# A change to a kernel

A Trainium2 kernel in raw Bass. Each change is traced through the code before it is run; then its result is given, and at the end why.

## The inputs

From the reference program:

~~~python
kernel_name = 'mk_adaln_d1_jaxref_r8_563a82'
_drawn_inputs = setup_inputs
def setup_inputs(seed: int=0):
    np.random.seed(seed)
    _w = jnp.asarray
    def _L0_attn_setup():
        import jax, jax.numpy as jnp
        import numpy as np
        D_HEAD = 64
        MASK_FILL = -1000000.0
        key = jax.random.key(seed)
        ks = jax.random.split(key, 5)
        batch, seq, d_model, n_heads, d_head = (4, 256, 128, 16, D_HEAD)
        bound_qkv = float(np.sqrt(6.0 / (d_model + n_heads * d_head)))
        bound_out = float(np.sqrt(6.0 / (d_head + n_heads * d_model)))
        return {'resid': jax.random.normal(ks[0], (batch, seq, d_model), dtype=jnp.float32), 'W_Q': jax.random.uniform(ks[1], (d_model, n_heads, d_head), jnp.float32, -bound_qkv, bound_qkv), 'W_K': jax.random.uniform(ks[2], (d_model, n_heads, d_head), jnp.float32, -bound_qkv, bound_qkv), 'W_V': jax.random.uniform(ks[3], (d_model, n_heads, d_head), jnp.float32, -bound_qkv, bound_qkv), 'W_out': jax.random.uniform(ks[4], (d_head, n_heads, d_model), jnp.float32, -bound_out, bound_out), 'b_out': jnp.zeros((d_model,), dtype=jnp.float32)}
    _L0_attn_in = _L0_attn_setup()
    def _L0_ffn_setup():
        import jax, jax.numpy as jnp
        import numpy as np
        from jax import lax
        D = 128
        H = 512
        E = 8
        TOPK = 2
        key = jax.random.key(seed)
        ks = jax.random.split(key, 7)
        s = 0.02
        return {'x': jax.random.normal(ks[0], (2, 256, D), dtype=jnp.float32), 'W1': jax.random.normal(ks[1], (E, D, H), dtype=jnp.float32) * s, 'b1': jnp.zeros((E, H), dtype=jnp.float32), 'W2': jax.random.normal(ks[2], (E, H, D), dtype=jnp.float32) * s, 'b2': jnp.zeros((E, D), dtype=jnp.float32), 'Wr': jax.random.normal(ks[3], (D, E), dtype=jnp.float32) * s, 'br': jnp.zeros((E,), dtype=jnp.float32)}
    _L0_ffn_in = _L0_ffn_setup()
    _L0_c = _w((lambda *s: np.random.randn(*s).astype(np.float32) * 0.05)(16, 128))
    _L0_wmod = _w((lambda *s: np.random.randn(*s).astype(np.float32) * 0.05)(128, 6 * 128) * 128 ** (-0.5))
    _d = {'L0_attn_resid': _L0_attn_in['resid'], 'L0_attn_W_Q': _L0_attn_in['W_Q'], 'L0_attn_W_K': _L0_attn_in['W_K'], 'L0_attn_W_V': _L0_attn_in['W_V'], 'L0_attn_W_out': _L0_attn_in['W_out'], 'L0_attn_b_out': _L0_attn_in['b_out'], 'L0_ffn_W1': _L0_ffn_in['W1'], 'L0_ffn_b1': _L0_ffn_in['b1'], 'L0_ffn_W2': _L0_ffn_in['W2'], 'L0_ffn_b2': _L0_ffn_in['b2'], 'L0_ffn_Wr': _L0_ffn_in['Wr'], 'L0_ffn_br': _L0_ffn_in['br'], 'L0_c': _L0_c, 'L0_wmod': _L0_wmod}
    _x0 = _d['L0_attn_resid']
    _d['L0_attn_resid'] = jax.random.normal(jax.random.fold_in(jax.random.key(seed), 1), (16, 512, 128), dtype=_x0.dtype)
    del _x0
    return _d
def setup_inputs(seed=0):
    import zlib
    import numpy as np
    out = dict(_drawn_inputs(seed))
    spreads = {'L0_attn_b_out': (0.0, 0.338),
     'L0_ffn_b1': (0.0, 0.8),
     'L0_ffn_b2': (0.0, 0.487),
     'L0_ffn_br': (0.0, 0.46)}
    factors = {'L0_attn_W_Q': 8.0,
     'L0_attn_W_K': 8.0,
     'L0_attn_W_V': 4.134,
     'L0_attn_W_out': 4.081,
     'L0_ffn_W1': 5.97,
     'L0_ffn_W2': 5.39,
     'L0_ffn_Wr': 3.655}
    for name, (base, spread) in spreads.items():
        noise = np.random.default_rng([zlib.crc32(name.encode()), seed]).standard_normal(out[name].shape)
        drawn = base * np.exp(spread * noise) if base else spread * noise
        out[name] = jnp.asarray(drawn.astype(out[name].dtype))
    for name, factor in factors.items():
        out[name] = (out[name] * factor).astype(out[name].dtype)
    return out
~~~

## The kernel

This version passes the check below. Parts that the changes do not touch are left out, as marked.

~~~python
from contextlib import ExitStack
import concourse.bass as bass
from concourse import mybir
F32 = mybir.dt.float32
F32R = mybir.dt.float32r
ALU = mybir.AluOpType
ACT = mybir.ActivationFunctionType
AX = mybir.AxisListType
ds = bass.ds
P = 128
EPS = 1e-5
NEG = -1e30
# ... lines 13 to 16 left out
ROW_AT = {3: 0, 2: 512, 0: 896, 1: 1024}
# ... lines 18 to 27 left out
def adaln_moe_kernel(nc, resid, W_Q, W_K, W_V, W_out, b_out, W1, b1, W2, b2, Wr, br, c_in, wmod, out):
    B, S, D = resid.shape
    NH, DH = W_Q.shape[1], W_Q.shape[2]
    E, _, H = W1.shape
    NT = S // P
    NP = NH // 2
    HC = H // P
    QK = NH * DH
    SCALE = float(DH) ** -0.5
    assert D == P and S == 512 and DH == 64 and NP == 8 and E == 8 and HC == 4 and B >= 3
    with ExitStack() as ctx:
        def sb(name, shape, dt=F32, at=ctx):
            return at.enter_context(nc.sbuf_tensor(name, shape, dt))
        def sem(name):
            return ctx.enter_context(nc.semaphore(name))
        banks = ctx.enter_context(nc.psum_tensor("banks", [P, 8, 512], F32))
        q_bank, k_bank = banks[:, 0, :], banks[:, 1, :]
        s_banks = [banks[:, 2 + i, :] for i in range(4)]
        z_bank, g_bank = banks[:, 6, :], banks[:, 7, :]
        T_BANK = [g_bank, s_banks[0], z_bank, g_bank, s_banks[1]]
        S_BANK = [s_banks[0:2], s_banks[2:4], [z_bank, g_bank]]
        x_all = sb("x_all", [P, B * NT, D])
        ident = sb("ident", [P, P])
        mod_cols = sb("mod_cols", [P, 6, B])
# ... lines 52 to 54 left out
        b1_cols = sb("b1_cols", [P, E * HC])
        b2_cols = sb("b2_cols", [P, E])
        wr_sb = sb("wr_sb", [D, E])
# ... lines 58 to 62 left out
        xn = sb("xn", [P, NT, D])
# ... lines 64 to 83 left out
        with ExitStack() as pa:
            def sa(name, shape, dt=F32):
                return sb(name, shape, dt, pa)
            wq = [sa("wq_hi", [P, QK], F32R), sa("wq_lo", [P, QK], F32R)]
            wk = [sa("wk_hi", [P, QK], F32R), sa("wk_lo", [P, QK], F32R)]
            wv = [sa("wv_hi", [P, QK], F32R), sa("wv_lo", [P, QK], F32R)]
# ... lines 90 to 93 left out
            wo = [sa("wo_hi", [P, NP, D], F32R), sa("wo_lo", [P, NP, D], F32R)]
# ... lines 95 to 97 left out
            mask_w = sa("mask_w", [P, 512])
            z_hi = sa("z_hi", [P, NP, S], F32R)
            z_lo = sa("z_lo", [P, NP, S], F32R)
            v_sb = sa("v_sb", [P, NT, QK])
            probs = sa("probs", [P, 2, 2, HEAD_COLS])
        with ExitStack() as pb:
            def sbb(name, shape, dt=F32):
                return sb(name, shape, dt, pb)
            assert QK == 2 * H and H == S and H == HC * D and 2 * HEAD_COLS == 5 * H
            w1_hi = sbb("w1_hi", [P, E, H], F32R)
            w1_lo = sbb("w1_lo", [P, E, H], F32R)
            w2_hi = sbb("w2_hi", [P, E, HC, D], F32R)
            w2_lo = sbb("w2_lo", [P, E, HC, D], F32R)
            hidden = sbb("hidden", [P, 2, HC, S])
            hid_lo = sbb("hid_lo", [P, 2, HC, S], F32R)
            hid_hi = sbb("hid_hi", [P, 2, HC, S], F32R)
# ... lines 114 to 118 left out
            h_hi = sa("h_hi", [P, S], F32R)
            h_lo = sa("h_lo", [P, S], F32R)
# ... lines 121 to 124 left out
            raw_w = [v_sb[:, i, :] for i in range(3)]
            raw_wo = hidden[:, 1, 2:4, :].rearrange("p c s -> p (c s)")
            zv = probs[:, 1, :, :].rearrange("p b n -> p (b n)")
            wmod_sb = zv[:, 0:6 * D]
            c_rows = zv[0:B, 1024:1024 + D]
            b1_rows = zv[0:E * HC, 1152:1152 + P]
            b2_rows = zv[0:E, 1600:1600 + D]
# ... lines 132 to 135 left out
            silu_c = zv[:, 1408:1408 + B]
            g_sign = [hidden[:, 1, 1, 0:B], hidden[:, 1, 1, 32:32 + B]]
            g_mag = [hidden[:, 1, 1, 64:64 + B], hidden[:, 1, 1, 96:96 + B]]
            flat_w = [tuple(w[:, :] for w in pair_w) for pair_w in (wq, wk, wv)]
# ... lines 140 to 153 left out
            y_result = sa("y_result", [P, NT, D])
# ... lines 155 to 162 left out
                return tuple(w[:, e, :, :].rearrange("p c d -> p (c d)") for w in (w2_hi, w2_lo))
            def raw_of(layer, e):
                return w_raw[:, e, :]
            def expert(b, e):
                return E * b + e
            load_expert = [[sem(f"load_w{layer}_{e}") for e in range(E)] for layer in (1, 2)]
            w_hi_ok, w_split_dve = sem("w_hi_ok"), sem("w_split_dve")
            def wait_split(engine, layer, e):
                engine.wait_ge(w_split_dve, E * (layer - 1) + e + 1)
            def wait_rounded(engine, layer, e):
                engine.wait_ge(w_hi_ok, E * (layer - 1) + e + 1)
            r_stat, r_mv, r_eps, r_rstd, r_xn = (sem(f"r_{n}") for n in ("stat", "mv", "eps", "rstd", "xn"))
            r_T_ps, r_full, r_hi, r_lo = (sem(f"r_{n}") for n in ("T_ps", "full", "hi", "lo"))
            r_logit_ps, r_shift, r_exp, r_w, r_wT_ps, r_wT = (
                sem(f"r_{n}") for n in ("logit_ps", "shift", "exp", "w", "wT_ps", "wT"))
            w_written = sem("w_written")
            w_laid = [sem(f"w_laid_{e}") for e in range(E)]
            r_chain = sem("r_chain")
            hid_ps, hid, hid_hi_act, hid_hi_dve, hid_lo_ok = (
                sem(n) for n in ("hid_ps", "hid", "hid_hi_act", "hid_hi_dve", "hid_lo_ok"))
            y_ps, y_weighted, y_summed, y_gated, out_ps = (
                sem(n) for n in ("y_ps", "y_weighted", "y_summed", "y_gated", "out_ps"))
            y_out, stored = sem("y_out"), sem("stored")
# ... lines 186 to 191 stand in the diff
            pool_zero = sem("pool_zero")
            pool_const = sem("pool_const")
            c_ps, b_ps = sem("c_ps"), sem("b_ps")
            exp_c = sem("exp_c")
            dve_chain = sem("dve_chain")
            c_ok = sem("c_ok")
            silu_ok = sem("silu_ok")
            mod_ok = sem("mod_ok")
            mod_ps = sem("mod_ps")
            gates_ok = sem("gates_ok")
            b_ok = sem("b_ok")
            w_split = sem("w_split")
            first_rounded = sem("first_rounded")
            first_split = sem("first_split")
            qk_ps = sem("qk_ps")
            s_ps = sem("s_ps")
            t_ps = sem("t_ps")
            z_ps = sem("z_ps")
            v_ps = sem("v_ps")
            lnT_ps = sem("lnT_ps")
            o_ps = sem("o_ps")
            oT_ps = sem("oT_ps")
            q_hi = sem("q_hi")
# ... lines 215 to 219 left out
            h_rounded = sem("h_rounded")
# ... lines 221 to 223 left out
            k_lo = sem("k_lo")
            t_dve = sem("t_dve")
            s_masked = sem("s_masked")
            rden = sem("rden")
            z_done = sem("z_done")
            ln_stat = sem("ln_stat")
            ln_mv = sem("ln_mv")
            ln_xn = sem("ln_xn")
            h_rest = sem("h_rest")
            o_gated = sem("o_gated")
            x_mid = sem("x_mid")
            p_norm = sem("p_norm")
            ln_eps = sem("ln_eps")
            ln_rstd = sem("ln_rstd")
            with nc.Block() as block:
                @block.sync
                def _(sp):
                    def body(b, first, last):
                        if not last:
                            sp.wait_ge(x_in, 16 * b + 16)
                            sp.dma_start(x_all[:, ds((b + 1) * NT, NT), :],
                                         resid[ds(b + 1, 1)].rearrange("b (t p) d -> p (b t) d", p=P))\
                                .then_inc(x_in, 16)
# ... lines 247 to 256 stand in the diff
                    def load_second(e):
                        wait_split(sp, 1, e)
                        sp.dma_start(raw_of(2, e).rearrange("p (c d) -> p c d", c=HC),
                                     W2[e].rearrange("(c p) d -> p c d", p=P)).then_inc(load_expert[1][e], 16)
                    def lay_weights(b, first):
                        sp.wait_ge(r_wT, b + 1)
                        sp.dma_start(w_kept[ds(b, 1)].rearrange("b e (t p) -> t e (b p)", p=P), w_T[:, :])\
                            .then_inc(w_written, 16)
                        sp.wait_ge(w_written, 16 * (b + 1))
                        for e in range(E):
                            if not first:
                                sp.wait_ge(y_weighted, expert(b - 1, e) + 1)
                            sp.dma_start(w_rows[:, e, :], w_kept[ds(b, 1), e, :].rearrange("b s -> (b s)").partition_broadcast(P))\
                                .then_inc(w_laid[e], 16)
                    def store(b):
                        sp.wait_ge(y_out, b + 1)
                        sp.dma_start(out[ds(b, 1)].rearrange("b (t p) d -> p (b t) d", p=P), y_result[:, :, :])\
                            .then_inc(stored, 16)
                    load_second(0)
                    load_second(1)
                    lay_weights(0, True)
                    for e in range(2, E):
                        load_second(e)
# ... lines 280 to 284 left out
                    batches(sp, experts)
                    for half in range(2):
                        sp.wait_ge(y_out, B + half)
                        sp.dma_start(out[B - 1, half * 2 * P:(half + 1) * 2 * P].rearrange("(t p) d -> p t d", p=P),
                                     y_result[:, 2 * half:2 * half + 2, :]).then_inc(stored, 16)
                    sp.wait_ge(stored, 16 * (B + 1))
                @block.gpsimd
                def _(pool):
                    def inv_std(b):
                        wait_alone(pool, ln_mv, NT * b + NT)
                        pool.tensor_scalar(var_eps[:, :], meanvar[:, :, 1], EPS, 1.0, ALU.add, ALU.mult)\
# ... lines 296 to 298 left out
                    pool.memset(ident[:, :], 0.0).then_inc(pool_zero, 1)
                    pool.memset(mask_w[:, :], 0.0).then_inc(pool_zero, 1)
                    pool.memset(neg_half[:, :], -0.5).then_inc(pool_const, 1)
                    pool.wait_ge(pool_zero, 2)
                    pool.affine_select(out=ident[:, :], in_=ident[:, :], compare_op=ALU.not_equal, fill=1.0,
                                       base=0, pattern=[[-1, P]], channel_multiplier=1).then_inc(pool_const, 1)
                    pool.affine_select(out=mask_w[:, 384:512], in_=mask_w[:, 384:512], compare_op=ALU.is_ge,
# ... lines 306 to 310 left out
                    for half in range(2):
                        pool.dma_start(raw_wo[half * DH:(half + 1) * DH, :].rearrange("p (n d) -> p n d", n=NP),
                                       wo_v[half]).then_inc(load_w[3], 16)
# ... lines 314 to 317 left out
                    def router_inv_std(b):
                        wait_alone(pool, r_mv, NT * b + NT)
                        pool.tensor_scalar(var_eps[:, :], meanvar[:, :, 1], EPS, 1.0, ALU.add, ALU.mult).then_inc(r_eps, 1)
# ... lines 321 to 324 left out
                    def add_expert(b, e):
# ... lines 326 to 328 left out
                        pool.tensor_tensor(acc[:, :], acc[:, :], y_w[:, :], ALU.add).then_inc(y_summed, 1)
# ... lines 330 to 355 left out
                def _(pe):
# ... lines 357 to 360 left out
                    h_cols = (h_hi[:, :], h_lo[:, :])
                    def project_q(b, p):
                        pe.wait_ge(h_rest, b + 1)
                        if not isinstance(b, int) or b > 0 or p > 0:
                            pe.wait_ge(q_lo, pair(1, b, p))
                        cols = slice(p * P, (p + 1) * P)
                        split_product(q_bank, (wq[0][:, cols], wq[1][:, cols]), h_cols).then_inc(qk_ps, 1)
                    def project_k(b, p):
                        if not isinstance(b, int) or b > 0 or p > 0:
                            pe.wait_ge(k_lo, pair(1, b, p))
                        cols = slice(p * P, (p + 1) * P)
                        split_product(k_bank, (wk[0][:, cols], wk[1][:, cols]), h_cols).then_inc(qk_ps, 1)
                    def h_transposes(b):
                        pe.wait_ge(ln_xn, NT * b + NT)
                        for t in range(NT):
                            mm = pe.transpose(s_banks[3][:, t * P:(t + 1) * P], xn[:, t, :], ident[:, :])
                        mm.then_inc(lnT_ps, 1)
                    def scores(b, p, u, begin, young):
# ... lines 379 to 388 left out
                        for r in UNITS[u]:
# ... lines 390 to 392 left out
                            for q, k, start, stop in ((q_hi2, k_hi2, True, False), (q_lo2, k_hi2, False, False),
                                                      (q_hi2, k_lo2, False, True)):
                                for h in range(2):
                                    own = slice(h * DH, (h + 1) * DH)
                                    mm = pe.matmul(S_BANK[u][h][:, at:at + n], q[own, p % 2, rows],
                                                   k[own, p % 2, 0:n], start=start, stop=stop)
                        mm.then_inc(s_ps, 1)
# ... lines 400 to 404 left out
                    def transposes(b, p, u, begin, step=None):
# ... lines 406 to 415 left out
                        for h, c, r, at in T_UNITS[u]:
                            src = ROW_AT[r] + c * P
                            mm = pe.transpose(T_BANK[u][:, at:at + P], probs[:, p % 2, h, src:src + P], ident[:, :])
                        mm.then_inc(t_ps, 1)
                    def weigh_values(b, p, step=None):
# ... lines 421 to 425 left out
                        for c in range(NT):
                            for h in range(2):
                                n = S - c * P
                                hc = (2 * p + h) * DH
                                mm = pe.matmul(z_bank[h * DH:(h + 1) * DH, c * P:S], v_sb[:, c, hc:hc + DH],
                                               probs_T[:, h, KEY_AT[c]:KEY_AT[c] + n], start=(c == 0), stop=(c == NT - 1))
                        mm.then_inc(z_ps, 1)
                    def values(b, p, n, i):
                        t, half = i % 4, (i // 4) % 2
                        if i == 8:
                            pe.wait_ge(h_rest, b + 2)
                        pe.wait_ge(s_masked, pair(8, b, p) + 8)
                        toks, cols = slice(t * P, (t + 1) * P), slice(half * 512, half * 512 + 512)
                        split_product(s_banks[2 + n], (h_hi[:, toks], h_lo[:, toks]),
                                      (wv[0][:, cols], wv[1][:, cols])).then_inc(v_ps, 1)
                    def project_out(b, half, masked):
                        pe.wait_ge(z_done, pair(1, b, 4 * half + 4))
                        pe.wait_ge(s_masked, masked)
                        for p in range(4 * half, 4 * half + 4):
                            begin, end = p == 4 * half, p == 4 * half + 3
                            pe.matmul(s_banks[3], wo[0][:, p, :], z_hi[:, p, :], start=begin, stop=False)
                            pe.matmul(s_banks[3], wo[1][:, p, :], z_hi[:, p, :], start=False, stop=False)
                            mm = pe.matmul(s_banks[3], wo[0][:, p, :], z_lo[:, p, :], start=False, stop=end)
                        mm.then_inc(o_ps, 1)
                    def attention_T(b, masked):
# ... lines 451 to 453 left out
                        for t in range(NT):
                            mm = pe.transpose(s_banks[3][:, t * P:(t + 1) * P], attn_T[:, t * P:(t + 1) * P], ident[:, :])
                        mm.then_inc(oT_ps, 1)
                    def norm_T(b, bank=hT_bank):
                        pe.wait_ge(r_xn, NT * b + NT)
                        for t in range(NT):
                            mm = pe.transpose(bank[:, t * P:(t + 1) * P], xn[:, t, :], ident[:, :])
                        mm.then_inc(r_T_ps, 1)
                    def router_logits(b, bank=logit_bank):
                        pe.wait_ge(r_full, b + 1)
                        for t in range(NT):
                            mm = pe.matmul(bank[:, t * E:(t + 1) * E], hf[:, t * P:(t + 1) * P],
                                           wr_sb[:, :], start=True, stop=True)
                        mm.then_inc(r_logit_ps, 1)
                    def weights_T(b, bank=wT_bank):
                        pe.wait_ge(r_w, b + 1)
                        pe.transpose(bank[0:NT * E, 0:P], w_now[:, :, :].rearrange("p t e -> p (t e)"), ident[:, :])\
                            .then_inc(r_wT_ps, 1)
                    def first_chunk(b, e, c, begin):
                        if not begin:
                            pe.wait_ge(hid, HC * expert(b, e - 1) + c + 1)
                        cols = slice(c * P, (c + 1) * P)
                        pe.matmul(banks[:, c, :], w1_hi[:, e, cols], h_hi[:, :], start=True, stop=False)
                        pe.matmul(banks[:, c, :], w1_lo[:, e, cols], h_hi[:, :], start=False, stop=False)
                        pe.matmul(banks[:, c, :], w1_hi[:, e, cols], h_lo[:, :], start=False, stop=True)\
                            .then_inc(hid_ps, 1)
                    def first_layer(b, e):
                        if e == 0:
                            pe.wait_ge(r_lo, b + 1)
                        for c in range(HC):
                            first_chunk(b, e, c, False)
                    def second_layer(b, e, young):
# ... lines 486 to 488 left out
                        for c in range(HC):
                            pe.wait_ge(hid_lo_ok, HC * expert(b, e) + c + 1)
# ... lines 491 to 493 left out
                            mm = pe.matmul(y_bank, w2_hi[:, e, c, :], lo, start=False, stop=(c == HC - 1))
                        mm.then_inc(y_ps, 1)
                    def sum_T(b):
                        pe.wait_ge(y_gated, b + 1)
                        for t in range(NT):
                            mm = pe.transpose(out_bank[:, t * P:(t + 1) * P], acc_gated[:, t * P:(t + 1) * P],
                                              ident[:, :])
                        mm.then_inc(out_ps, 1)
                    def body(b, first, last):
                        if not first:
                            values(b - 1, NP - 1, 0, 8)
                        for p in range(NP):
# ... lines 506 to 508 left out
                            if begin:
                                pe.wait_ge(b_ok, 1)
# ... lines 511 to 533 left out
                            if has_next:
                                project_q(*nxt)
                            if begin:
                                pe.wait_ge(w_split, 2)
                            if has_next:
                                project_k(*nxt)
# ... lines 540 to 549 left out
                            if p == 4 and not first:
                                attention_T(b - 1, pair(8, b, p) + 8)
                            if p == 5 and not last:
                                pe.wait_ge(s_masked, pair(8, b, p) + 8)
                                h_transposes(b + 1)
                            if p == 5 and last:
                                pe.wait_ge(s_masked, pair(8, b, p) + 8)
                                norm_T(0, s_banks[3])
                            if p == 7 and last:
                                pe.wait_ge(s_masked, pair(8, b, p) + 8)
                                router_logits(0, s_banks[2])
                            if not begin:
                                transposes(*prev, 2, young, (b, p))
                                transposes(*prev, 3, young, (b, p))
                                transposes(*prev, 4, young, (b, p))
                            if len(now) > 2:
                                pe.wait_ge(v_done, 1)
                                values(b, p, 1, now[2])
                                pe.wait_ge(v_done, 2)
                            if now and p < 7:
                                values(b, p, 0, now[-1])
                            if p == 2 and not first:
                                project_out(b - 1, 1, pair(8, b, p) + 8)
                            if first and p == 6:
# ... lines 574 to 596 stand in the diff
                    transposes(end, NP - 1, 0, False)
                    transposes(end, NP - 1, 1, False)
                    pe.wait_ge(r_lo, 1)
                    wait_split(pe, 1, 0)
                    first_chunk(0, 0, 0, True)
                    first_chunk(0, 0, 1, True)
                    transposes(end, NP - 1, 2, False)
                    transposes(end, NP - 1, 3, False)
                    transposes(end, NP - 1, 4, False)
                    pe.wait_ge(t_act, pair(2, end, NP - 1) + 1)
                    first_chunk(0, 0, 2, True)
                    pe.wait_ge(t_dve, pair(3, end, NP - 1) + 3)
                    first_chunk(0, 0, 3, True)
                    weigh_values(end, NP - 1)
                    weights_T(0, s_banks[2])
                    wait_split(pe, 1, 1)
                    first_chunk(0, 1, 0, False)
                    first_chunk(0, 1, 1, False)
                    project_out(end, 1, pair(8, end, NP))
                    first_chunk(0, 1, 2, False)
                    first_chunk(0, 1, 3, False)
                    attention_T(end, None)
                    def experts(b, first, last):
# ... lines 620 to 648 left out
                    for t in range(NT):
                        if t % 2 == 0:
                            pe.wait_ge(half_gated, t // 2 + 2)
                        mm = pe.transpose(banks[:, 6 + t // 2, t % 2 * P:(t % 2 + 1) * P], acc_gated[:, t * P:(t + 1) * P],
                                          ident[:, :])
                        if t % 2 == 1:
                            mm.then_inc(out_ps, 1)
                @block.scalar
                def _(act):
                    def h_evac(b):
                        act.wait_ge(lnT_ps, b + 1)
                        if not isinstance(b, int) or b > 0:
                            act.wait_ge(h_rest, b)
                        act.activation(hf[:, :], s_banks[3], ACT.Identity, bias=mod_cols[:, 0, ds(b, 1)],
                                       scale=mod_cols[:, 1, ds(b, 1)]).then_inc(h_full, 1)
                    def round_q(b, p, reused):
                        act.wait_ge(qk_ps, pair(2, b, p) + 1)
                        if reused:
                            act.wait_ge(s_ps, pair(3, b, p) - 3)
                        act.activation(q_hi2[:, p % 2, :], q_bank, ACT.Copy).then_inc(q_hi, 1)
                    def round_k(b, p):
                        act.wait_ge(qk_ps, pair(2, b, p) + 2)
                        act.activation(k_hi2[:, p % 2, :], k_bank, ACT.Copy).then_inc(k_hi, 1)
# ... lines 672 to 676 left out
                    def exponentials(b, p, h, u, rows=None):
                        for i, r in enumerate(UNITS[u]):
# ... lines 679 to 684 left out
                                           accum_out=denom[:, p % 2, col:col + 1]).then_inc(p_exp, 1)
                    def round_h(b):
                        act.wait_ge(h_full, b + 1)
                        if not isinstance(b, int) or b > 0:
                            act.wait_ge(qk_ps, pair(2, b, 0))
                        act.activation(h_hi[:, :], hf[:, :], ACT.Copy).then_inc(h_rounded, 1)
                    def round_z(b, p):
                        act.wait_ge(z_ps, pair(1, b, p) + 1)
                        act.activation(z_hi[:, p, :], z_bank, ACT.Copy).then_inc(z_rounded, 1)
                    def half_out(b):
                        act.wait_ge(o_ps, 2 * b + 1)
                        if not isinstance(b, int) or b > 0:
                            act.wait_ge(o_gated, b)
                        act.activation(o_part[:, :], s_banks[3], ACT.Identity, bias=bo_gated[:, ds(b, 1)],
                                       scale=gate_cols[:, 0, ds(b, 1)]).then_inc(o_half, 1)
                    def values_out(b, n, i):
                        cols = slice((i // 4) % 2 * 512, (i // 4) % 2 * 512 + 512)
                        act.wait_ge(v_ps, 8 * b + i + 1)
                        act.activation(v_sb[:, i % 4, cols], s_banks[2 + n], ACT.Copy).then_inc(v_done, 1)
                    def round_weights(i):
                        (hi, lo), raw, load = flat_w[i], (raw_w + [raw_wo])[i], load_w[i]
                        begin = P if i < 2 else 0
                        act.wait_ge(load, 32 if i == 3 else 16)
# ... lines 708 to 726 stand in the diff
                        act.wait_ge(r_T_ps, b + 1)
                        if not isinstance(b, int) or b > 0:
                            act.wait_ge(r_lo, b)
                        else:
                            act.wait_ge(h_rest, B)
                        act.activation(hf[:, :], bank, ACT.Identity, bias=mod_cols[:, 3, ds(b, 1)],
                                       scale=mod_cols[:, 4, ds(b, 1)]).then_inc(r_full, 1)
                    def logit_exp(b):
                        act.wait_ge(r_shift, b + 1)
                        act.activation(expd[:, :, :], shifted[:, :, :], ACT.Exp).then_inc(r_exp, 1)
                    def router_round_h(b):
                        act.wait_ge(r_full, b + 1)
                        if not isinstance(b, int) or b > 0:
                            act.wait_ge(hid_ps, HC * expert(b, 0))
                        else:
                            act.wait_ge(qk_ps, 2 * NP * B)
                        act.activation(h_hi[:, :], hf[:, :], ACT.Copy).then_inc(r_hi, 1)
                    def weights_out(b, bank=wT_bank):
                        act.wait_ge(r_wT_ps, b + 1)
                        if not isinstance(b, int) or b > 0:
                            act.wait_ge(w_written, 16 * b)
                        act.activation(w_T[:, :], bank[0:NT * E, 0:P], ACT.Copy).then_inc(r_wT, 1)
                    def gate_sum(b):
# ... lines 750 to 757 left out
                    def hidden_chunk(b, e, c, young):
                        act.wait_ge(hid_ps, HC * expert(b, e) + c + 1)
                        if not young:
                            act.wait_ge(hid_lo_ok, HC * expert(b, e - 2) + c + 1)
                        act.activation(hidden[:, e % 2, c, :], banks[:, c, :], ACT.Gelu,
                                       bias=b1_cols[:, e * HC + c:e * HC + c + 1]).then_inc(hid, 1)
                    def round_chunk(b, e, c, young):
                        act.wait_ge(hid, HC * expert(b, e) + c + 1)
# ... lines 766 to 768 left out
                    def body(b, first, last):
                        for p in range(NP):
# ... lines 771 to 802 left out
                            if p == 5 and last:
                                router_h_evac(0, s_banks[3])
# ... lines 805 to 825 left out
                    weights_out(0, s_banks[2])
# ... lines 827 to 862 left out
                def _(dve):
# ... lines 864 to 871 left out
                    def ln_apply(b, tiles=range(NT)):
                        dve.wait_ge(ln_rstd, b + 1)
                        if not isinstance(b, int) or b > 0:
                            dve.wait_ge(lnT_ps, b)
                        for t in tiles:
                            dve.tensor_scalar(xn[:, t, :], x_all[:, ds(b * NT + t, 1), :].rearrange("p a d -> p (a d)"),
                                              meanvar[:, t, 0:1], rstd[:, t:t + 1], ALU.subtract, ALU.mult)\
                                .then_inc(ln_xn, 1)
                    def rest_h(b):
                        dve.wait_ge(h_rounded, b + 1)
                        dve.tensor_tensor(h_lo[:, :], hf[:, :], h_hi[:, :].bitcast(F32), ALU.subtract).then_inc(h_rest, 1)
                    def rest_q(b, p):
                        dve.wait_ge(q_hi, pair(1, b, p) + 1)
                        dve.tensor_tensor(q_lo2[:, p % 2, :], q_bank, q_hi2[:, p % 2, :].bitcast(F32),
                                          ALU.subtract).then_inc(q_lo, 1)
                    def rest_k(b, p):
                        dve.wait_ge(k_hi, pair(1, b, p) + 1)
                        dve.tensor_tensor(k_lo2[:, p % 2, :], k_bank, k_hi2[:, p % 2, :].bitcast(F32),
                                          ALU.subtract).then_inc(k_lo, 1)
                    def evac_T(b, p, u, begin):
# ... lines 892 to 894 left out
                        bank = T_BANK[u]
                        if u < 4:
                            dst, src = probs_T[:, u // 2, 0:512], bank
                        else:
                            dst, src = probs_T[:, :, 1024:1280], bank.rearrange("p (h n) -> p h n", h=2)
                        dve.tensor_copy(dst, src).then_inc(t_dve, 1)
                    def mask_and_max(b, p, h, u):
                        wait_alone(dve, s_ps, pair(3, b, p) + (2, 3, 1)[u])
                        for r in UNITS[u]:
                            at, n, col = ROW_AT[r], (r + 1) * P, ROW_IN_BANK[r]
                            dve.tensor_tensor_reduce(out=probs[:, p % 2, h, at:at + n],
                                                     in0=S_BANK[u][h][:, col:col + n],
                                                     in1=mask_w[:, 512 - n:512], scale=-SCALE, scalar=BIG,
                                                     op0=ALU.add, op1=ALU.min,
# ... lines 909 to 913 left out
                    def rest_z(b, p):
                        dve.wait_ge(z_rounded, pair(1, b, p) + 1)
                        dve.tensor_tensor(z_lo[:, p, :], z_bank, z_hi[:, p, :].bitcast(F32), ALU.subtract)\
                            .then_inc(z_done, 1)
                    def gate_attention(b):
# ... lines 919 to 922 left out
                        dve.scalar_tensor_tensor(out=attn_T[:, :], in0=s_banks[3], scalar=gate_cols[:, 0, ds(b, 1)],
                                                 in1=o_part[:, :], op0=ALU.mult, op1=ALU.add).then_inc(o_gated, 1)
                    def add_attention(b):
                        dve.wait_ge(oT_ps, b + 1)
                        xs = x_all[:, ds(b * NT, NT), :]
                        dve.tensor_tensor(xs, s_banks[3].rearrange("p (t d) -> p t d", t=NT), xs, ALU.add)\
                            .then_inc(x_mid, 1)
                    done = [0]
                    def link(ins):
                        done[0] += 1
                        ins.then_inc(dve_chain, 1)
                        dve.wait_ge(dve_chain, done[0])
# ... lines 935 to 938 left out
                    def split_weights(i):
                        (hi, lo), raw = flat_w[i], (raw_w + [raw_wo])[i]
                        begin = P if i < 2 else 0
                        dve.wait_ge(w_rounded, i + 1)
                        dve.tensor_tensor(lo[:, begin:QK], raw[:, begin:QK], hi[:, begin:QK].bitcast(F32), ALU.subtract)\
                            .then_inc(w_split, 1)
                    def split_first(i):
                        (hi, lo), raw = flat_w[i], raw_w[i]
                        dve.wait_ge(first_rounded, i + 1)
                        dve.tensor_tensor(lo[:, 0:P], raw[:, 0:P], hi[:, 0:P].bitcast(F32), ALU.subtract)\
                            .then_inc(first_split, 1)
                    def gate(g):
                        raw, sign, mag = mod_cols[:, (2, 5)[g], :], g_sign[g], g_mag[g]
                        link_alone(dve.tensor_scalar(sign, raw, 0.0, 2.0, ALU.is_ge, ALU.mult))
                        link_alone(dve.tensor_scalar(sign, sign, 1.0, None, ALU.subtract))
                        link_alone(dve.tensor_tensor(mag, raw, sign, ALU.mult))
                        dve.scalar_tensor_tensor(out=gate_cols[:, g, :], in0=mag, scalar=GATE_MIN, in1=sign,
                                                 op0=ALU.max, op1=ALU.mult).then_inc(gates_ok, 1)
                    def gate_bias():
                        dve.wait_ge(gates_ok, 1)
                        dve.wait_ge(load_kept, 48)
                        link(dve.tensor_scalar(bo_gated[:, :], gate_cols[:, 0, :], bo_col[:, :], None, ALU.mult))
                    dve.wait_ge(c_ps, 1)
                    dve.tensor_copy(c_cols, g_bank[:, 0:B]).then_inc(c_ok, 1)
                    dve.wait_ge(exp_c, 1)
                    link(dve.tensor_scalar(e1_c, e_c, 1.0, None, ALU.add))
                    link(dve.reciprocal(sig_c, e1_c))
# ... lines 966 to 986 stand in the diff
                    def router_link(b, ins):
                        links[0] += 1
                        ins.then_inc(r_chain, 1)
                        wait_alone(dve, r_chain, CHAIN * b + links[0])
                    def norm_stats(b):
                        links[0] = 0
                        if isinstance(b, int) and b == 0:
                            dve.wait_ge(x_mid, 1)
                        for t in range(NT):
                            dve.bn_stats(stats[:, t, :], tile_of(x_all, b, t)).then_inc(r_stat, 1)
                        for t in range(NT):
                            wait_alone(dve, r_stat, NT * b + t + 1)
                            dve.bn_aggr(meanvar[:, t, :], stats[:, t, :]).then_inc(r_mv, 1)
                    def norm_rows(b, tiles=range(NT)):
                        dve.wait_ge(r_rstd, b + 1)
                        if isinstance(b, int) and b == 0:
                            dve.wait_ge(lnT_ps, B)
                        for t in tiles:
                            dve.tensor_scalar(xn[:, t, :], tile_of(x_all, b, t), meanvar[:, t, 0:1], rstd[:, t:t + 1],
                                              ALU.subtract, ALU.mult).then_inc(r_xn, 1)
                    def router_rest_h(b):
                        dve.wait_ge(r_hi, b + 1)
                        dve.tensor_tensor(h_lo[:, :], hf[:, :], h_hi[:, :].bitcast(F32), ALU.subtract)\
                            .then_inc(r_lo, 1)
                    def choose(b, bank=logit_bank):
                        dve.wait_ge(r_logit_ps, b + 1)
                        router_link(b, dve.tensor_tensor(logits[:, :, :], bank.rearrange("p (t e) -> p t e", t=NT),
                                                  br_b[:, :].unsqueeze(1).broadcast_to([P, NT, E]), ALU.add))
# ... lines 1015 to 1020 left out
                    def weights(b):
                        dve.wait_ge(r_exp, b + 1)
                        router_link(b, dve.tensor_tensor(kept[:, :, :], expd[:, :, :], chosen[:, :, :], ALU.mult))
                        router_link(b, dve.tensor_reduce(w_sum[:, :], kept[:, :, :], AX.X, ALU.add))
# ... lines 1025 to 1032 left out
                    def rest_chunk(b, e, c, young):
# ... lines 1034 to 1036 left out
                        else:
                            dve.wait_ge(hid, HC * expert(b, e) + c + 1)
# ... lines 1039 to 1044 left out
                    def weigh_expert(b, e, begin):
# ... lines 1046 to 1051 left out
                        dve.scalar_tensor_tensor(out=acc[:, :] if e == 0 else y_w[:, :], in0=y_banks[e % 2],
                                                 scalar=b2_cols[:, e:e + 1], in1=w_rows[:, e, :],
                                                 op0=ALU.add, op1=ALU.mult).then_inc(y_weighted, 1)
                    def finish(b, begin):
# ... lines 1056 to 1058 left out
                        dve.tensor_tensor(y_result[:, :, :], out_bank.rearrange("p (t d) -> p t d", t=NT),
                                          x_all[:, ds(b * NT, NT), :], ALU.add).then_inc(y_out, 1)
# ... lines 1061 to 1115 left out
                    choose(0, s_banks[2][:, 0:NT * E])
# ... lines 1117 to 1126 left out
                    for c in range(HC):
# ... lines 1128 to 1130 left out
                    def experts(b, first, last):
                        for e in range(E):
# ... lines 1133 to 1135 left out
                            for c in range(HC):
# ... lines 1137 to 1159 left out
                    dve.scalar_tensor_tensor(out=acc_gated[:, :], in0=y_w[:, :], scalar=gate_cols[:, 1, B - 1:B],
                                             in1=acc_gated[:, :], op0=ALU.mult, op1=ALU.add).then_inc(half_gated, 1)
                    dve.wait_ge(y_ps, expert(B - 1, E - 1) + 1)
                    dve.wait_ge(w_laid[E - 1], 16 * B)
                    for half in range(2):
                        cols = slice(half * 2 * P, (half + 1) * 2 * P)
                        dve.scalar_tensor_tensor(out=acc[:, cols], in0=y_banks[(E - 1) % 2][:, cols],
                                                 scalar=b2_cols[:, E - 1:E], in1=w_rows[:, E - 1, cols],
                                                 op0=ALU.add, op1=ALU.mult).then_inc(half_weighed, 1)
                    dve.wait_ge(half_gated, 1)
                    for half in range(2):
                        cols = slice(half * 2 * P, (half + 1) * 2 * P)
                        dve.wait_ge(half_weighed, half + 1)
                        dve.scalar_tensor_tensor(out=acc_gated[:, cols], in0=acc[:, cols], scalar=gate_cols[:, 1, B - 1:B],
                                                 in1=acc_gated[:, cols], op0=ALU.mult, op1=ALU.add).then_inc(half_gated, 1)
                    dve.wait_ge(stored, 16 * (B - 1))
                    for half in range(2):
                        dve.wait_ge(out_ps, B + half)
                        dve.tensor_tensor(y_result[:, 2 * half:2 * half + 2, :],
                                          banks[:, 6 + half, 0:2 * P].rearrange("p (t d) -> p t d", t=2),
                                          x_all[:, (B - 1) * NT + 2 * half:(B - 1) * NT + 2 * half + 2, :], ALU.add)\
# ... lines 1181 to 1199 left out
~~~

## The check

Each version is built for the chip and then run in the instruction-level simulator with its race detector on. The run must end, and the outputs must be finite and agree with the reference within bounds. A version can fail by a data race, a semaphore race, a deadlock, NaN or inf, wrong values, a read of memory that it has not written, or a refusal by the build. The simulator fills memory that was never written with NaN and refuses most reads of bytes that still belong to an earlier tile.

## Change 1, to the kernel above

~~~diff
--- before.py
+++ after.py
@@ -186,6 +186,7 @@
             half_weighed, half_gated = sem("half_weighed"), sem("half_gated")
             load_c, load_b = sem("load_c"), sem("load_b")
             load_w = [sem(f"load_w_{n}") for n in "qkvo"]
+            load_first = [sem(f"load_first_{n}") for n in "qk"]
             w_rounded = sem("w_rounded")
             load_mod = sem("load_mod")
             load_kept = sem("load_kept")
@@ -247,10 +248,13 @@
                     sp.dma_start(c_rows, c_in).then_inc(load_c, 16)
                     sp.dma_start(x_all[:, 0:NT, :], resid[0].rearrange("(t p) d -> p t d", p=P)).then_inc(x_in, 16)
                     sp.dma_start(wmod_sb, wmod).then_inc(load_mod, 16)
-                    for dst, src, load in zip(raw_w, (W_Q, W_K, W_V), load_w):
-                        sp.dma_start(dst, src.rearrange("d h c -> d (h c)")).then_inc(load, 16)
+                    for i, src in enumerate((W_Q, W_K)):
+                        sp.dma_start(raw_w[i][:, 0:P], src.rearrange("d h c -> d (h c)")[:, 0:P]).then_inc(load_first[i], 16)
                     sp.dma_start(b1_rows, b1.rearrange("e (c p) -> (e c) p", p=P)).then_inc(load_b, 16)
                     sp.dma_start(b2_rows, b2).then_inc(load_b, 16)
+                    for i, src in enumerate((W_Q, W_K)):
+                        sp.dma_start(raw_w[i][:, P:QK], src.rearrange("d h c -> d (h c)")[:, P:QK]).then_inc(load_w[i], 16)
+                    sp.dma_start(raw_w[2], W_V.rearrange("d h c -> d (h c)")).then_inc(load_w[2], 16)
                     batches(sp, body)
                     for e in range(E):
                         sp.dma_start(raw_of(1, e), W1[e]).then_inc(load_expert[0][e], 16)
@@ -574,23 +578,41 @@
                                 pe.wait_ge(w_split, 4)
                             if p == 6:
                                 project_out(b, 0, pair(8, b, p) + 8)
+                    def keep_busy(n):
+                        for _ in range(n):
+                            pe.matmul(z_bank[:, 0:P], ident[:, :], mask_w[:, 384:512], start=True, stop=True)
                     pe.wait_ge(pool_const, 3)
                     pe.wait_ge(load_c, 16)
                     pe.transpose(g_bank[:, 0:B], c_rows, ident[0:B, 0:B]).then_inc(c_ps, 1)
                     pe.wait_ge(silu_ok, 1)
                     pe.wait_ge(load_mod, 16)
-                    for j in range(6):
-                        mm = pe.matmul(s_banks[0][:, j * B:(j + 1) * B], wmod_sb[:, j * D:(j + 1) * D], silu_c,
-                                       start=True, stop=True)
-                    mm.then_inc(mod_ps, 1)
-                    h_transposes(0)
+                    def modulation(bank, js):
+                        for j in js:
+                            mm = pe.matmul(bank[:, j * B:(j + 1) * B], wmod_sb[:, j * D:(j + 1) * D], silu_c,
+                                           start=True, stop=True)
+                        mm.then_inc(mod_ps, 1)
+                    modulation(s_banks[0], (0, 1))
+                    modulation(s_banks[1], (2, 3))
+                    for t in range(NT):
+                        pe.wait_ge(ln_xn, t + 1)
+                        mm = pe.transpose(s_banks[3][:, t * P:(t + 1) * P], xn[:, t, :], ident[:, :])
+                    mm.then_inc(lnT_ps, 1)
+                    modulation(s_banks[1], (4, 5))
+                    keep_busy(2)
+                    pe.wait_ge(h_rounded, 1)
                     pe.wait_ge(first_split, 1)
-                    project_q(0, 0)
+                    pe.matmul(q_bank, wq[0][:, 0:P], h_hi[:, :], start=True, stop=False)
+                    pe.matmul(q_bank, wq[1][:, 0:P], h_hi[:, :], start=False, stop=False)
                     pe.wait_ge(first_split, 2)
-                    project_k(0, 0)
+                    pe.matmul(k_bank, wk[0][:, 0:P], h_hi[:, :], start=True, stop=False)
+                    pe.matmul(k_bank, wk[1][:, 0:P], h_hi[:, :], start=False, stop=False)
+                    pe.wait_ge(h_rest, 1)
+                    pe.matmul(q_bank, wq[0][:, 0:P], h_lo[:, :], start=False, stop=True).then_inc(qk_ps, 1)
+                    pe.matmul(k_bank, wk[0][:, 0:P], h_lo[:, :], start=False, stop=True).then_inc(qk_ps, 1)
                     pe.wait_ge(load_b, 32)
                     pe.transpose(g_bank[:, B:B + E * HC], b1_rows, ident[0:E * HC, 0:E * HC])
                     pe.transpose(g_bank[:, 64:64 + E], b2_rows, ident[0:E, 0:E]).then_inc(b_ps, 1)
+                    keep_busy(7)
                     end = B - 1
                     batches(pe, body)
                     weigh_values(end, NP - 2)
@@ -708,19 +730,19 @@
                         act.activation(hi[:, begin:QK], raw[:, begin:QK], ACT.Copy).then_inc(w_rounded, 1)
                     def round_first(i):
                         (hi, lo), raw = flat_w[i], raw_w[i]
-                        act.wait_ge(load_w[i], 16)
+                        act.wait_ge(load_first[i], 16)
                         act.activation(hi[:, 0:P], raw[:, 0:P], ACT.Copy).then_inc(first_rounded, 1)
                     act.wait_ge(c_ok, 1)
                     act.activation(e_c, c_cols, ACT.Exp, scale=-1.0).then_inc(exp_c, 1)
                     round_first(0)
+                    round_first(1)
                     act.wait_ge(mod_ok, 1)
                     h_evac(0)
                     round_h(0)
-                    round_first(1)
                     round_weights(0)
-                    round_weights(1)
                     round_q(0, 0, False)
                     round_k(0, 0)
+                    round_weights(1)
                     round_weights(2)
                     round_weights(3)
                     def router_h_evac(b, bank=hT_bank):
@@ -966,21 +988,23 @@
                     dve.wait_ge(c_ok, 1)
                     dve.tensor_tensor(silu_c, c_cols, sig_c, ALU.mult).then_inc(silu_ok, 1)
                     ln_stats(0)
+                    dve.wait_ge(mod_ps, 1)
+                    link(dve.tensor_copy(mod_cols[:, 0:2, :].rearrange("p j b -> p (j b)"), s_banks[0][:, 0:2 * B]))
+                    dve.tensor_scalar(mod_cols[:, 1, :], mod_cols[:, 1, :], 1.0, None, ALU.add).then_inc(mod_ok, 1)
                     ln_apply(0)
-                    dve.wait_ge(mod_ps, 1)
-                    link(dve.tensor_copy(mod_cols[:, :, :].rearrange("p j b -> p (j b)"), s_banks[0][:, 0:6 * B]))
+                    split_first(0)
+                    split_first(1)
+                    dve.wait_ge(mod_ps, 3)
+                    link(dve.tensor_copy(mod_cols[:, 2:6, :].rearrange("p j b -> p (j b)"), s_banks[1][:, 2 * B:6 * B]))
                     link(dve.tensor_scalar(mod_cols[:, 4, :], mod_cols[:, 4, :], 1.0, None, ALU.add))
-                    dve.tensor_scalar(mod_cols[:, 1, :], mod_cols[:, 1, :], 1.0, None, ALU.add).then_inc(mod_ok, 1)
-                    split_first(0)
                     rest_h(0)
-                    split_first(1)
                     split_weights(0)
+                    dve.wait_ge(b_ps, 1)
+                    dve.tensor_copy(b1_cols[:, :], g_bank[:, B:B + E * HC])
+                    dve.tensor_copy(b2_cols[:, :], g_bank[:, 64:64 + E]).then_inc(b_ok, 1)
                     rest_q(0, 0)
                     rest_k(0, 0)
                     split_weights(1)
-                    dve.wait_ge(b_ps, 1)
-                    dve.tensor_copy(b1_cols[:, :], g_bank[:, B:B + E * HC])
-                    dve.tensor_copy(b2_cols[:, :], g_bank[:, 64:64 + E]).then_inc(b_ok, 1)
                     split_weights(2)
                     CHAIN = 5 + NT
                     links = [0]
~~~

### Trace

1. The hunks, in order.
- Hunk 1 adds two semaphores, `load_first[0..1]`.
- Hunk 2 (SP) splits the W_Q and W_K loads into columns 0:128 on `load_first[i]` and 128:1024 on `load_w[i]`. The b1 and b2 loads go between them and W_V goes last.
- Hunk 3 (PE) adds `keep_busy` matmuls into `z_bank[:, 0:P]` reading `ident` and `mask_w[:, 384:512]`. Modulation becomes three groups: j=0,1 in `s_banks[0]`, and j=2,3 and j=4,5 in `s_banks[1]`, so `mod_ps` counts to 3. The first transposes wait on `ln_xn` tile by tile. The first q and k products are written out and interleaved.
- Hunk 4 (ACT) makes `round_first` wait on `load_first[i]`, moves `round_first(1)` earlier and moves `round_weights(1)` later.
- Hunk 5 (DVE) copies `mod_cols` in two parts, waiting on `mod_ps` 1 and 3. `ln_apply(0)`, `split_first` and the b1/b2 copies move.

2. Loads. Each `load_first[i]` carries one DMA and is waited at 16 by `round_first(i)`, which reads `raw[:, 0:P]` only. `round_weights(i)` reads `begin:QK` with `begin = P if i < 2`, behind `load_w[i]` at 16, which is now exactly that column range. `split_first(i)` reads raw 0:128 after `first_rounded` i+1, and `split_weights(i)` after `w_rounded` i+1; ACT still increments both in order 0,1 and 0,1,2,3. The two DMAs into one `raw_w[i]` name disjoint columns. `load_b` keeps two DMAs and a wait at 32. The strided source has 512-byte rows, which is legal.

3. Modulation, B=16. Group one writes bank 2, columns 0:32; `mod_ps`=1. Group two writes bank 3, columns 32:64; `mod_ps`=2. Group three writes bank 3, columns 64:96; `mod_ps`=3. Does DVE's read of bank 2 at `mod_ps` 1 collide with PE? The next PE writes go to banks 3, 5, 6, 0, 1 and 7, so no. DVE reads `s_banks[1][:, 32:96]` at `mod_ps` 3, after all bank-3 writes; 64 columns match `mod_cols[:, 2:6, :]`, 4×16. Each matmul has `start=True, stop=True`. The Trainium skill, "PSUM — Partial Sum Buffer", states that such a matmul clears bits and not data, so columns 32:64 survive group three. The `mod_ps` increments all come from PE matmuls, which complete in program order, so 1 and 3 are unambiguous.

4. Later writes to banks 2 and 3 by `scores(0,0,...)`. These need `q_hi2` and the DVE-made `q_lo2`; the waits inside `scores` are left out. DVE's `rest_h(0)` follows the linked copy of bank 3, and PE waits `h_rest` 1 before finishing q, so both copies precede every body matmul. Closed by `pe.wait_ge(h_rest, 1)`.

5. `mod_ok`. `h_evac(0)` reads `mod_cols[:, 0]` and `[:, 1]`. The copy is linked, the +1 on column group 1 increments `mod_ok`, and ACT waits for it. Groups 3 and 4 are read by `router_h_evac`, which for b=0 waits `h_rest` B; `rest_h(0)` follows the linked +1 on group 4. `gate(g)` reads groups 2 and 5 on DVE; its call is left out, and it is not among the printed prologue lines before the copy. `link` is still called the same way, and `done` counts itself.

6. Transposes. Tile t waits `ln_xn` t+1 for t=0..3; `ln_apply(0)` increments once per tile, 1..4. `lnT_ps` is incremented on the last. The bank is `s_banks[3]` (bank 5), read by `h_evac(0)` after `lnT_ps` 1, while PE writes bank 3 and bank 6. No shared bank there.

7. `keep_busy` operands. `ident` and `mask_w[:, 384:512]` are both fp32 in SBUF, 128×128, written by Pool before `pool_const` reaches 3 (`neg_half` memset, `ident` select, and a third whose increment is left out, on the `mask_w` select that begins in print). PE's first line is `pe.wait_ge(pool_const, 3)`. The mask holds 0 or a finite fill, times an identity, so the product is finite. The output is in bank 6, which no other engine touches in the prologue. Does the junk reach a result? `weigh_values` starts with `start=(c == 0)` over `0:S` for each half of partitions; `S_BANK[2][0]` and `T_BANK[2]` are written with start or by transposes. All are PE writes in program order after the filler, and every reader waits on those later matmuls. The junk is overwritten or unread.

8. Interleaved q and k groups. They use banks 0 and 1, separate zero regions, each with one `start=True`. The terms are hi·hi, lo·hi, hi·lo; the body of `split_product` is left out, but the same three terms appear in `first_chunk`. `h_hi` is read after `h_rounded` 1, `wq[1]` after `first_split` 1, `wk[1]` after `first_split` 2, `h_lo` after `h_rest` 1. `wq[0]` and `wk[0]` are ACT writes reached through `first_rounded` then `first_split`. `qk_ps` goes 1 for q and 2 for k, as `round_q` and `round_k` expect. ACT reads bank 0 at `qk_ps` 1 while PE writes bank 1, which is a different bank. All operands stay float32r.

9. b1/b2 in `g_bank`. PE writes columns 16:48 and 64:72 after `silu_ok`, hence after the `c_cols` copy. DVE copies after `b_ps` 1, with `b_ok` on the second copy as before, and PE's body has `pe.wait_ge(b_ok, 1)` at `begin`. During the copies PE runs `keep_busy(7)` in bank 6, not 7. The copies only move earlier on DVE.

10. Deadlock, run in order. DVE: silu, `ln_stats(0)`, `mod_ps` 1 (PE needs only `silu_ok`, `load_mod`), `mod_ok`, `ln_apply(0)`. PE: transposes, group three, then `h_rounded`. ACT: `round_first(0)`, `(1)` need DMAs only; then `mod_ok`, `h_evac(0)`, `round_h(0)`. DVE: `split_first` twice, `mod_ps` 3, `rest_h(0)`, `split_weights(0)` (ACT's `round_weights(0)` needs a DMA only), `b_ps` 1 (PE needs `h_rest` 1, already given, and `load_b`), `rest_q`, `rest_k`, `split_weights(1)`. ACT reaches `round_weights(1)` after `round_k(0,0)`, which needs `qk_ps` 2, given in the prologue. PE's `w_split` 2 follows. No cycle forms.

11. Reuse of `raw_w` as `v_sb` and `zv` as `probs[:, 1]`. Moving `round_weights(1)` later leaves it before ACT's body, and `split_weights(1)` still precedes `split_weights(2)` on DVE. Some of the waits guarding the first `values_out` are left out, and they are unchanged. `wmod_sb` and `b1_rows` are read by prologue PE instructions before `scores`, whose `s_ps` gates the first write of `probs`.

12. Weighing. No fault is certain on the printed lines. The riskiest new accesses are the DVE read of bank 3, closed by `dve.wait_ge(mod_ps, 3)` and `pe.wait_ge(h_rest, 1)`, and the filler in `z_bank`, closed by `pe.wait_ge(pool_const, 3)` and the later starting matmuls. Two more semaphores is small growth; the total cannot be formed. The forecast is a pass.

Verdict before the run: it passes the check (chance of passing: 85 in 100).

### Result

The version passed the check. It also gave the right result on a Trainium2 chip.

## Why change 1 passed

A near version failed with a data race:

~~~text
PsumBankConflict: PSUM bank conflict (core 0): DVE READ(banks) and the earlier PE WRITE(banks) both use PSUM bank 2, partitions 0-31, and nothing orders them: the earlier instruction is PE instruction #5 and engine DVE is only synchronized with PE instructions through #3.
Prior Instruction I-715 :  PE Matmult out=[dt.float32@banks_set+1072:[[4096, 128], [1, 16]]] in=[dt.float32@probs_set+3968:[[5120, 128], [1, 16]], dt.float32@probs_set+2944:[[5120, 128], [1, 128]]] start_tensor_calc=True stop_tensor_calc=True tile_size=(128, 128) tile_position=(0, 0)  update:S[mod_ps]++1
[cut]
~~~

From that version to this one:

~~~diff
--- before.py
+++ after.py
@@ -587,16 +587,16 @@
                     pe.wait_ge(silu_ok, 1)
                     pe.wait_ge(load_mod, 16)
-                    def modulation(js):
+                    def modulation(bank, js):
                         for j in js:
-                            mm = pe.matmul(s_banks[0][:, j * B:(j + 1) * B], wmod_sb[:, j * D:(j + 1) * D], silu_c,
+                            mm = pe.matmul(bank[:, j * B:(j + 1) * B], wmod_sb[:, j * D:(j + 1) * D], silu_c,
                                            start=True, stop=True)
                         mm.then_inc(mod_ps, 1)
-                    modulation((0, 1))
-                    modulation((2, 3))
+                    modulation(s_banks[0], (0, 1))
+                    modulation(s_banks[1], (2, 3))
                     for t in range(NT):
                         pe.wait_ge(ln_xn, t + 1)
                         mm = pe.transpose(s_banks[3][:, t * P:(t + 1) * P], xn[:, t, :], ident[:, :])
                     mm.then_inc(lnT_ps, 1)
-                    modulation((4, 5))
+                    modulation(s_banks[1], (4, 5))
                     keep_busy(2)
                     pe.wait_ge(h_rounded, 1)
@@ -996,5 +996,5 @@
                     split_first(1)
                     dve.wait_ge(mod_ps, 3)
-                    link(dve.tensor_copy(mod_cols[:, 2:6, :].rearrange("p j b -> p (j b)"), s_banks[0][:, 2 * B:6 * B]))
+                    link(dve.tensor_copy(mod_cols[:, 2:6, :].rearrange("p j b -> p (j b)"), s_banks[1][:, 2 * B:6 * B]))
                     link(dve.tensor_scalar(mod_cols[:, 4, :], mod_cols[:, 4, :], 1.0, None, ALU.add))
                     rest_h(0)
~~~

The weakest place is DVE's early read of the modulation result. After `dve.wait_ge(mod_ps, 1)` DVE copies `s_banks[0][:, 0:2 * B]`, bank 2, columns 0:32. Only the j=0,1 matmuls are then known complete, and PE goes straight on to j=2,3.

In the near version those matmuls also wrote `s_banks[0]`, at columns 32:64. The message names this pair: a DVE read and a PE write in bank 2, where the write carries `update:S[mod_ps]++1`. PE's opening instructions are the transpose and then j=0 to 3, so #3 is j=1 and #5 is j=3. The output offset confirms it: `banks_set+1072` is 2×512 + 48, bank 2 at column 3×16.

The columns are disjoint, but the Trainium skill, "PSUM — Partial Sum Buffer", states that two engines on one bank and quadrant collide whatever the address. The message applies that rule. The near version on a chip: not run.

`modulation(s_banks[1], (2, 3))` and `modulation(s_banks[1], (4, 5))` move those writes to bank 3. DVE reads `s_banks[1][:, 2 * B:6 * B]` only after `dve.wait_ge(mod_ps, 3)`. PE returns to banks 2 and 3 only after `pe.wait_ge(h_rest, 1)`, which follows both linked copies. The original kernel kept all six matmuls in bank 2 safely, because its single increment sat on the last one.

The trace in hindsight. Step 3 decided it: it asked whether DVE's read of bank 2 at `mod_ps` 1 meets a PE write, and found the following writes in banks 3, 5, 6, 0, 1 and 7. No printed line falsifies any step. Step 12 ranked the bank-3 read and the filler in `z_bank` as riskiest; the near version points to the bank-2 read, closed by `modulation(s_banks[1], (2, 3))`. Steps 5, 7, 8 and 11 rested on left-out lines: the `gate(g)` call, the mask fill and third `pool_const` increment, `split_product`, and some of the waits before `values_out`. The pass settles those doubts and the semaphore total for this version.

To carry over. When a group of matmuls is split so that a reader starts after the first part, list the PSUM banks that PE writes until the next wait that ties it to that reader. None may be the bank being read in the same 32-partition quadrant, even at disjoint columns.
